# A change to a kernel

A Trainium2 kernel in raw Bass. Each change is traced through the code before it is run; then its result is given, and at the end why.

## The inputs

From the reference program:

~~~python
kernel_name = 'mk_adj_preln_d2_adj_r2_cf561b'
_drawn_inputs = setup_inputs
def setup_inputs(seed: int=0):
    np.random.seed(seed)
    _w = jnp.asarray
    def _rec_inputs():
        import jax
        import jax.numpy as jnp
        _gk = jax.random.key(seed)
        x = 7.22e-05 + 1 * jax.random.normal(jax.random.fold_in(_gk, 1), (4096, 512), jnp.float32)
        _a = jax.random.bernoulli(jax.random.fold_in(_gk, 2), 0.00390625, (4096, 4096))
        _a = jnp.logical_or(_a, jnp.swapaxes(_a, -1, -2))
        _a = jnp.logical_or(_a, jnp.eye(4096, dtype=bool))
        adj = _a.astype(jnp.int32)
        return (x, adj)
    x, adj = _rec_inputs()
    def _L0_gnn_setup():
        import jax, jax.numpy as jnp
        import numpy as np
        N = 4096
        F_IN = 512
        F_OUT = 512
        ALPHA = 0.2
        NEG_INF = -9000000000000000.0
        key = jax.random.key(seed)
        k0, k1, k2, k3, k4 = jax.random.split(key, 5)
        input = jax.random.normal(k0, (N, F_IN), dtype=jnp.float32)
        W = jax.random.normal(k1, (F_IN, F_OUT), dtype=jnp.float32) * np.sqrt(2.0 / (F_IN + F_OUT)).astype(np.float32)
        a1 = jax.random.normal(k2, (F_OUT, 1), dtype=jnp.float32) * 0.05
        a2 = jax.random.normal(k3, (F_OUT, 1), dtype=jnp.float32) * 0.05
        adj = jax.random.randint(k4, (N, N), 0, 2, dtype=jnp.int32)
        return {'input': input, 'adj': adj, 'W': W, 'a1': a1, 'a2': a2}
    _L0_gnn_all = _L0_gnn_setup()
    _L0_gnn_in = {k: v for k, v in _L0_gnn_all.items() if k in ('W', 'a1', 'a2')}
    del _L0_gnn_all
    def _L1_gnn_setup():
        import jax, jax.numpy as jnp
        import numpy as np
        N, D, O = (4096, 512, 512)
        key = jax.random.key(seed)
        ks = jax.random.split(key, 6)
        s = 1.0 / np.sqrt(D)
        x = jax.random.normal(ks[0], (N, D), dtype=jnp.float32)
        adj = jax.random.randint(ks[1], (N, N), 0, 2, dtype=jnp.int32)
        Wf = jax.random.normal(ks[2], (D, D), dtype=jnp.float32) * s
        Wg = jax.random.normal(ks[3], (D, D), dtype=jnp.float32) * s
        W = jax.random.normal(ks[4], (D, O), dtype=jnp.float32) * s
        bf = jnp.zeros((D,), dtype=jnp.float32)
        bg = jnp.zeros((D,), dtype=jnp.float32)
        bW = jnp.zeros((O,), dtype=jnp.float32)
        return {'x': x, 'adj': adj, 'Wf': Wf, 'bf': bf, 'Wg': Wg, 'bg': bg, 'W': W, 'bW': bW}
    _L1_gnn_all = _L1_gnn_setup()
    _L1_gnn_in = {k: v for k, v in _L1_gnn_all.items() if k in ('Wf', 'bf', 'Wg', 'bg', 'W', 'bW')}
    del _L1_gnn_all
    return {'x': x, 'adj': adj, 'L0_gnn_W': _L0_gnn_in['W'], 'L0_gnn_a1': _L0_gnn_in['a1'], 'L0_gnn_a2': _L0_gnn_in['a2'], 'L1_gnn_Wf': _L1_gnn_in['Wf'], 'L1_gnn_bf': _L1_gnn_in['bf'], 'L1_gnn_Wg': _L1_gnn_in['Wg'], 'L1_gnn_bg': _L1_gnn_in['bg'], 'L1_gnn_W': _L1_gnn_in['W'], 'L1_gnn_bW': _L1_gnn_in['bW']}
def setup_inputs(seed=0):
    import zlib
    import numpy as np
    out = dict(_drawn_inputs(seed))
    spreads = {'L1_gnn_bf': (0.0, 0.1), 'L1_gnn_bg': (0.0, 0.419), 'L1_gnn_bW': (0.0, 0.1)}
    factors = {}
    for name, (base, spread) in spreads.items():
        noise = np.random.default_rng([zlib.crc32(name.encode()), seed]).standard_normal(out[name].shape)
        drawn = base * np.exp(spread * noise) if base else spread * noise
        out[name] = jnp.asarray(drawn.astype(out[name].dtype))
    for name, factor in factors.items():
        out[name] = (out[name] * factor).astype(out[name].dtype)
    return out
~~~

## The kernel

This version passes the check below. Parts that the changes do not touch are left out, as marked.

~~~python
from contextlib import ExitStack
import concourse.bass as bass
from concourse import mybir
F32 = mybir.dt.float32
F16 = mybir.dt.float16
BF16 = mybir.dt.bfloat16
I32 = mybir.dt.int32
ALU = mybir.AluOpType
ACT = mybir.ActivationFunctionType
AX_X = mybir.AxisListType.X
P = 128
SLOPE = 0.2
EPS = 1e-5
H_SCALE = 2.0 ** 10
W_SCALE = 2.0 ** 12
Q_SCALE = 2.0 ** 9
S_SCALE = Q_SCALE * H_SCALE
P_SCALE = 2.0 ** 14
MASK = 9e15 * S_SCALE
def graph_layers(nc, x, adj, W0, a1, a2, Wf, bf, Wg, bg, W1, bW, out):
    N, D = x.shape
    NT = N // P
    C = D // P
    NQ = 4
    QW = N // NQ
    JQ = QW // P
    JB = 512
    NJ = N // JB
    BQ = QW // JB
    x1 = nc.dram_tensor("x1_scratch", [N, D], F32, kind="Internal").ap()
    with ExitStack() as ctx:
        def sb(name, shape, dt):
            return ctx.enter_context(nc.sbuf_tensor(name, shape, dt))
        def sem(name):
            return ctx.enter_context(nc.semaphore(name))
        V_hi = sb("V_hi", [P, NT, D], F16)
        V_lo = sb("V_lo", [P, NT, D], F16)
        K = sb("K", [P, 2, C, N], F16)
        adj_sb = sb("adj_sb", [P, 2, QW], I32)
        mask_sb = sb("mask_sb", [P, 2, QW], BF16)
        score = sb("score", [P, N], F32)
        p_nat = sb("p_nat", [P, 2, 2, QW], F16)
        PT = sb("PT", [P, NQ, 2, JQ, P], F16)
# ... lines 44 to 47 left out
        u_row = sb("u_row", [P, D], F32)
# ... lines 49 to 71 left out
        def f32_rows(region):
            return region.bitcast(F32).rearrange("p (c n) -> p c n", n=D)
# ... lines 74 to 77 left out
        W0_16 = pt_flat[:, 2 * C * D:4 * C * D].rearrange("p (s c n) -> p s c n", s=2, c=C)
        w1_f32 = shared[:, 0:C * D].rearrange("p (c n) -> p c n", c=C)
        W1_16 = score[:, C * D:2 * C * D].bitcast(F16).rearrange("p (s c n) -> p s c n", s=2, c=C)
        vecs = f32_rows(adj_sb[:, :, :].rearrange("p a b -> p (a b)"))
# ... lines 82 to 92 left out
        h_f32 = [score[:, C * D + r * D:C * D + (r + 1) * D] for r in range(4)]
        h_halves = [h_nat[:, :, :]] + [t.bitcast(F16).rearrange("p (s n) -> p s n", s=2)
                                       for t in (work[:, :], xres[:, 0, :], xres[:, 1, :])]
        wl = [f32_rows(pt_flat[:, i * 2 * C * D:(i + 1) * 2 * C * D]) for i in range(2)]
        ws = p_nat[:, :, :, :].rearrange("p a b (c n) -> p a (b c) n", n=D)
        sh16 = shared[:, :].bitcast(F16).rearrange("p (m s c n) -> p m s c n", m=2, s=2, c=C)
        M_hi, M_lo = sh16[:, 0, 0], sh16[:, 0, 1]
        q_hi, q_lo = sh16[:, 1, 0], sh16[:, 1, 1]
        ps_o = [ctx.enter_context(nc.psum_tensor(f"ps_o{i}", [P, D], F32)) for i in range(2)]
        ps_q = [ctx.enter_context(nc.psum_tensor(f"ps_q{i}", [P, D], F32)) for i in range(2)]
        ps_s = [ctx.enter_context(nc.psum_tensor(f"ps_s{i}", [P, JB], F32)) for i in range(4)]
        ps_v = [[ps_q[0], ps_q[1], ps_s[3]], [ps_q[0], ps_q[1], ps_o[0]]]
        V1_M, V1_Q = 18, 24
        ps_f, ps_row, ps_col = ps_s[0], ps_s[1], ps_s[2]
        NG = NT // 4
        V_TAIL = 3 * (NG - 1) + 1
        def group_values(g):
            if isinstance(g, int) and g < 2:
                return [(n, n % 3) for n in ((0, 1, 2), (3,))[g]]
            return [(g * 3 + (k - 2), (k + 1) % 3) for k in range(3)]
        def evacuated(g):
            if not isinstance(g, int):
                return group_values(g)
            return {0: [], 1: group_values(0), 2: group_values(1) + group_values(2)}.get(g, group_values(g))
        w0_in = sem("w0_in")
        params_in = sem("params_in")
        x_in = [sem(f"x_in{i}") for i in range(8)]
        xres_in = [sem(f"xres_in{i}") for i in range(2)]
        adj_in = [sem(f"adj_in{i}") for i in range(2)]
        h0_out = [sem(f"h0_out{i}") for i in range(8)]
        h1_out = sem("h1_out")
        pt_in = [sem(f"pt_in{q}") for q in range(NQ)]
        x1_out = [sem(f"x1_out{i}") for i in range(2)]
        y_out = [sem(f"y_out{i}") for i in range(2)]
        w1_in = sem("w1_in")
        wfg_in = sem("wfg_in")
        wt_in = [sem(f"wt_in{i}") for i in range(2)]
        stood = sem("stood")
        consts = sem("consts")
        zeroed = sem("zeroed")
        tick = sem("tick")
        w_split = sem("w_split")
        w_hi_done = sem("w_hi_done")
        picks_done = sem("picks_done")
        spread_out = sem("spread_out")
        spread_used = sem("spread_used")
        u_diag = sem("u_diag")
        u_spread = sem("u_spread")
# ... lines 141 to 156 left out
        v_ready = sem("v_ready")
        v_biased = sem("v_biased")
        v_hi_done = sem("v_hi_done")
        v_lo_done = sem("v_lo_done")
# ... lines 161 to 181 left out
        s_ready = sem("s_ready")
        s_relu = sem("s_relu")
        def at_least(eng, semaphore, value):
            if not isinstance(value, int) or value > 0:
                eng.wait_ge(semaphore, value)
        def query_bank(g, c):
            return (ps_s[c] if isinstance(g, int) and g == 0 else ps_q[c % 2])[:, :]
        def until(eng, semaphore, value):
            if isinstance(value, int):
                at_least(eng, semaphore, value)
            else:
                eng.wait_ge(semaphore, value).then_inc(stood, 1)
        def in_threes(eng, lo, hi, body):
            with eng.Fori(lo // 3, hi // 3, 1) as three:
                for k in range(3):
                    body(three * 3 + k, k)
        def in_pairs(eng, count, body, peeled=1):
            for n in range(2 * peeled):
                body(n, n % 2)
            with eng.Fori(peeled, count // 2 - 1, 1) as pair:
                for r in range(2):
                    body(pair * 2 + r, r)
            body(count - 2, 0)
            body(count - 1, 1)
        def rows(t, n):
            return t[bass.ds(n * P, P), :]
        block = ctx.enter_context(nc.Block())
        @block.sync
        def _(sp):
            def broadcast(v):
                return v.rearrange("(a n) -> a n", a=1).broadcast_to([P, D])
            def load_x(n, r4, g2):
                sp.dma_start(xin[g2][:, r4, :], rows(x, n)).then_inc(x_in[4 * g2 + r4], 16)
# ... lines 215 to 217 left out
            for i, v in enumerate((a1, a2)):
                sp.dma_start(vecs[:, i, :], broadcast(v.rearrange("a b -> (a b)"))).then_inc(w0_in, 16)
            for n in range(4):
                load_x(n + 4, n, 1)
            def group0(g, g2):
                for r in range(4):
                    n = g * 4 + r
                    until(sp, h_hi_done, n + 1)
                    until(sp, h_lo_done, n + 1)
                    if r == 0:
                        until(sp, f_ready, g - 1)
                    sp.dma_start_transpose(K_blocks[:, :, bass.ds(n * P, P)],
                                           h_halves[r].rearrange("p s n -> p (s n)")).then_inc(h0_out[4 * g2 + r], 16)
            def group0_and_x(g, g2):
                group0(g, g2)
                if not (isinstance(g, int) and g >= NG - 2):
                    for r in range(4):
                        load_x(g * 4 + (r + 8), r, g2)
                if isinstance(g, int) and g == 0:
                    for i, v in enumerate((bf, bg)):
                        sp.dma_start(vecs[:, 2 + i, :], broadcast(v)).then_inc(params_in, 16)
                    sp.dma_start(wf_nat, Wf.rearrange("(c p) n -> p c n", p=P)).then_inc(params_in, 16)
                    sp.dma_start(wg_nat, Wg.rearrange("(c p) n -> p c n", p=P)).then_inc(params_in, 16)
            in_pairs(sp, NG, group0_and_x)
            sp.wait_ge(vectors_done, 1)
            def load_adj(n, q, at):
                until(sp, mask_done, at + q - 1)
                sp.dma_start(adj_sb[:, q % 2, :], adj[bass.ds(n * P, P), q * QW:(q + 1) * QW]).then_inc(adj_in[q % 2], 16)
            def transpose_p(q, at):
                until(sp, p_lo_done, at + q + 1)
                until(sp, pv_done, at - NQ + q + 1)
                sp.dma_start_transpose(PT[:, q].rearrange("p s j i -> p (s j) i"),
                                       p_nat[:, q % 2].rearrange("p s n -> p (s n)")).then_inc(pt_in[q], 16)
            def store_x1(n, r):
                until(sp, x1_done, n + 1)
                sp.dma_start(rows(x1, n), xres[:, r, :]).then_inc(x1_out[r], 16)
            def load_xres(n, r, stored):
                if stored is not None:
                    sp.wait_ge(x1_out[r], stored)
                    until(sp, h_done, NT + n - 1)
                sp.dma_start(xres[:, r, :], rows(x, n)).then_inc(xres_in[r], 16)
            def transpose_h1(n):
                until(sp, h_hi_done, NT + n + 1)
                until(sp, h_lo_done, NT + n + 1)
                sp.dma_start_transpose(K_blocks[:, :, bass.ds(n * P, P)],
                                       h_nat[:, :, :].rearrange("p s n -> p (s n)")).then_inc(h1_out, 16)
# ... lines 264 to 273 left out
            def layer0(n, r):
# ... lines 275 to 288 left out
                if isinstance(n, int) and n == 0:
                    sp.wait_ge(v_ready, NT)
                if last:
                    sp.dma_start(vecs[:, 2, :], bW.rearrange("(a n) -> a n", a=1).broadcast_to([P, D])).then_inc(w1_in, 16)
                    sp.dma_start(adj_sb[:, 0, :], adj[0:P, 0:QW]).then_inc(adj_in[0], 16)
                transpose_p(2, n * NQ)
# ... lines 295 to 302 left out
            for n in range(NT - 2, NT):
                store_x1(n, n % 2)
                transpose_h1(n)
            sp.wait_ge(pv_done, NT * NQ)
            for i, w in enumerate((Wf, Wg)):
                sp.dma_start(wl[i], w.rearrange("(c p) n -> p c n", p=P)).then_inc(wfg_in, 16)
            for i in range(2):
                sp.wait_ge(w_split, 2 + i + 1)
                for half in range(2):
                    for c in range(C):
                        sp.dma_start_transpose(sh16[:, i, half, :, c * P:(c + 1) * P],
                                               ws[:, half, c, :]).then_inc(wt_in[i], 16)
            B = NT * NQ
            sp.wait_ge(v_biased, NT)
            sp.dma_start(adj_sb[:, 1, :], adj[0:P, QW:2 * QW]).then_inc(adj_in[1], 16)
            load_adj(0, 2, B)
            load_adj(0, 3, B)
            load_adj(1, 0, B + NQ)
            load_adj(1, 1, B + NQ)
            for r in range(2):
                sp.wait_ge(x1_out[r], NT // 2 * 16)
                sp.wait_ge(h_done, 2 * NT)
                sp.dma_start(xres[:, r, :], x1[r * P:(r + 1) * P, :]).then_inc(xres_in[r], 16)
            def layer1(n, r):
                for q in range(NQ):
                    transpose_p(q, B + n * NQ)
                if not (isinstance(n, int) and n == NT - 1):
                    load_adj(n + 1, 2, B + n * NQ + NQ)
                    load_adj(n + 1, 3, B + n * NQ + NQ)
                if not (isinstance(n, int) and n == 0):
                    m, s = n - 1, 1 - r
                    until(sp, y_final, n)
                    sp.dma_start(rows(out, m), xres[:, s, :]).then_inc(y_out[s], 16)
                if not (isinstance(n, int) and n >= NT - 2):
                    load_adj(n + 2, 0, B + n * NQ + 2 * NQ)
                    load_adj(n + 2, 1, B + n * NQ + 2 * NQ)
                if not (isinstance(n, int) and (n == 0 or n == NT - 1)):
                    m, s = n - 1, 1 - r
                    sp.wait_ge(y_out[s], (m - s) * 8 + 16)
                    sp.dma_start(xres[:, s, :], rows(x1, n + 1)).then_inc(xres_in[s], 16)
            in_pairs(sp, NT, layer1)
            sp.wait_ge(y_final, NT)
            sp.dma_start(rows(out, NT - 1), xres[:, 1, :]).then_inc(y_out[1], 16)
# ... lines 346 to 348 left out
        def _(pool):
# ... lines 350 to 357 left out
            def inverse_deviation(k, tiles, used):
                s = slice(0, tiles)
                until(pool, aggr_done, k + 1)
                nc.gpsimd.tensor_scalar(ve[:, s], mean_var[:, s, 1], EPS, H_SCALE ** -2,
                                        ALU.add, ALU.mult).then_inc(ve_done, 1)
                pool.wait_ge(ve_done, k + 1)
                at_least(pool, h_done, used)
                nc.gpsimd.tensor_tensor(rstd[:, s], ve[:, s], mhalf[:, s], ALU.pow).then_inc(rstd_done, 1)
# ... lines 366 to 371 left out
        def _(act):
            def split_hi(w, hi, loaded, value, done):
                act.wait_ge(loaded, value)
                nc.scalar.mul(hi, w, W_SCALE).then_inc(done, 1)
            def value_hi(n, k):
                act.wait_ge(v_ready, n + 1)
                nc.scalar.activation(V_hi[:, bass.ds(n, 1), :], ps_v[0][k][:, :].rearrange("p (a n) -> p a n", a=1),
                                     ACT.Copy, scale=1.0 / W_SCALE).then_inc(v_hi_done, 1)
            def spread_end(g):
                act.wait_ge(spread_out, g + 1)
                nc.scalar.copy(shared[:, bass.ds(g * D, D)], ps_row[:, :])
                nc.scalar.copy(f1[:, bass.ds(g * 4, 4)], ps_col[:, 0:4]).then_inc(spread_used, 1)
            def take_f(g):
                if not (isinstance(g, int) and g == 0):
                    spread_end(g - 1)
                act.wait_ge(f_ready, g + 1)
                nc.scalar.activation(f_rows, ps_f[0:4, :], ACT.Copy,
                                     scale=1.0 / (H_SCALE * W_SCALE)).then_inc(f_done, 1)
            def group0(g, g2):
                first = isinstance(g, int) and g == 0
                def relu_h(r):
                    n = g * 4 + r
                    if r == 0:
                        act.wait_ge(shift_done, g + 1)
                    at_least(act, h_lo_done, n - 3)
                    nc.scalar.activation(h_f32[r], xin[g2][:, r, :], ACT.Relu, bias=shift[:, r:r + 1],
                                         scale=rstd[:, r:r + 1]).then_inc(h_done, 1)
                def high_half(r):
                    act.wait_ge(h_done, g * 4 + (r + 1))
                    if not first:
                        act.wait_ge(h0_out[4 * (1 - g2) + r], (g - g2) * 8 + 16 * g2)
                    nc.scalar.copy(h_halves[r][:, 0, :], h_f32[r]).then_inc(h_hi_done, 1)
# ... lines 404 to 415 left out
            def mask(q, at):
                act.wait_ge(adj_in[q % 2], at * 8 + 16 * (q // 2 + 1))
                at_least(act, z_done, at + q - 1)
                nc.scalar.activation(mask_sb[:, q % 2, :], adj_sb[:, q % 2, :], ACT.Relu,
                                     bias=mask_bias[:, :], scale=-MASK).then_inc(mask_done, 1)
            def exp_quarter(q, at, scale):
                nc.scalar.activation(score[:, q * QW:(q + 1) * QW], score[:, q * QW:(q + 1) * QW], ACT.Exp,
                                     bias=neg_max[:, :], scale=scale,
                                     accum_out=qsum[:, q:q + 1]).then_inc(exp_done, 1)
            def p_hi(q, at):
                act.wait_ge(exp_done, at + q + 1)
                if q >= 2:
                    act.wait_ge(pt_in[q - 2], at * 4 + 16)
                else:
                    at_least(act, pt_in[q + 2], at * 4)
                nc.scalar.mul(p_nat[:, q % 2, 0, :], score[:, q * QW:(q + 1) * QW], P_SCALE).then_inc(p_hi_done, 1)
            def add_f1(n, q):
                s = slice(q * QW, (q + 1) * QW)
                until(act, z_done, n * NQ + q + 1)
                nc.scalar.activation(score[:, s], score[:, s], ACT.Identity,
                                     bias=f1[:, bass.ds(n, 1)]).then_inc(y_done, 1)
            def relu_out(n, r):
                act.wait_ge(pv_done, n * NQ + NQ)
                act.wait_ge(sum_chain, 2 * n + 2)
                at_least(act, h_used, n)
                nc.scalar.activation(work[:, :], ps_o[r][:, :], ACT.Relu, scale=rinv[:, r:r + 1]).then_inc(o_relu, 1)
            def norm1(n, r):
                act.wait_ge(shift_done, NG + n + 1)
                nc.scalar.activation(work[:, :], xres[:, r, :], ACT.Relu, bias=shift[:, 0:1],
                                     scale=rstd[:, 0:1]).then_inc(h_done, 1)
                act.wait_ge(h_done, NT + n + 1)
                at_least(act, h1_out, n * 16)
                nc.scalar.copy(h_nat[:, 0, :], work[:, :]).then_inc(h_hi_done, 1)
            tail = iter(range(V_TAIL + 3, NT))
            def spare(count=1):
                for _, v in zip(range(count), tail):
                    value_hi(v, v % 3)
# ... lines 453 to 514 left out
            for n in range(NT - 2, NT):
                relu_out(n, n % 2)
                norm1(n, n % 2)
            def value_hi1(n, k):
                act.wait_ge(v_biased, n + 1)
                nc.scalar.copy(V_hi[:, bass.ds(n, 1), :],
                               ps_v[1][k][:, :].rearrange("p (a n) -> p a n", a=1)).then_inc(v_hi_done, 1)
            def weight_hi(i):
                act.wait_ge(wfg_in, 2 * 16)
                if i:
                    act.wait_ge(wt_in[0], 8 * 16)
                nc.scalar.mul(ws[:, 0], wl[i], W_SCALE).then_inc(w_hi_done, 1)
            def query_hi(g):
                for c in range(C):
                    act.wait_ge(q_biased, g * C + c + 1)
                    nc.scalar.copy(q_hi[:, c, :], query_bank(g, c)).then_inc(q_hi_done, 1)
            B = NT * NQ
            def relu_scores(n):
                at = B + n * NQ
                first = isinstance(n, int) and n == 0
                for q in range(NQ):
                    if not first:
                        mask(q, at)
                    act.wait_ge(p_lo_done, at - NQ + q + 1)
                    for b in range(BQ):
                        j = q * BQ + b
                        until(act, s_ready, n * NJ + j + 1)
                        nc.scalar.activation(score[:, j * JB:(j + 1) * JB], ps_s[j % 4][:, :], ACT.Relu,
                                             bias=u[:, bass.ds(n, 1)]).then_inc(s_relu, 1)
                    if first:
                        mask(q, at)
            def layer1(n, r4, queries):
                at = B + n * NQ
                act.wait_ge(sum_chain, 2 * NT + 2 * n)
                act.wait_ge(max_chain, 3 * NT + 2 * n + 2)
                for q in range(2):
                    exp_quarter(q, at, 1.0 / S_SCALE)
                p_hi(0, at)
                for q in range(2, NQ):
                    exp_quarter(q, at, 1.0 / S_SCALE)
                    p_hi(q - 1, at)
                p_hi(3, at)
                if not (isinstance(n, int) and n == NT - 1):
                    relu_scores(n + 1)
                if queries is not None:
                    query_hi(queries)
            in_threes(act, 0, 6, value_hi1)
            weight_hi(0)
            in_threes(act, 6, 12, value_hi1)
            weight_hi(1)
            in_threes(act, 12, V1_M, value_hi1)
            act.wait_ge(m_ready, C)
            for c in range(C):
                nc.scalar.activation(M_hi[:, c, :], ps_s[c][:, :], ACT.Copy, scale=1.0 / W_SCALE).then_inc(m_hi_done, 1)
            in_threes(act, V1_M, V1_Q, value_hi1)
            query_hi(0)
            in_threes(act, V1_Q, NT - 2, value_hi1)
            value_hi1(NT - 2, 0)
            value_hi1(NT - 1, 1)
            act.wait_ge(u_done, NT + 1)
            relu_scores(0)
            with act.Fori(0, NT // 4 - 1, 1) as g:
                for r in range(4):
                    layer1(g * 4 + r, r, g + 1 if r == 2 else None)
            for r in range(4):
                layer1(NT - 4 + r, r, None)
        @block.vector
        def _(dve):
            ticks = [0]
            def ticked(ins):
                ins.then_inc(tick, 1)
                ticks[0] += 1
                return ticks[0]
            def split_lo(w, hi, lo):
                return nc.vector.scalar_tensor_tensor(out=lo, in0=w, scalar=W_SCALE, in1=hi,
                                                      op0=ALU.mult, op1=ALU.subtract)
            def dot(o, a, b, scale, acc):
                return nc.vector.tensor_tensor_reduce(out=o, in0=a, in1=b, scale=scale, scalar=0.0,
                                                      op0=ALU.mult, op1=ALU.add, accum_out=acc)
            def rank_one(pairs):
                t = ticks[0]
                for w, vec, scale, acc in pairs:
                    at_least(dve, tick, t)
                    t = ticked(dot(junk, w, vecs[:, vec, :], scale, acc))
                dve.wait_ge(tick, t)
            def aggregate(k, tiles, bn_count):
                dve.wait_ge(bn_done, bn_count)
                until(dve, rstd_done, k)
                until(dve, shift_done, k)
                for r in range(tiles):
                    last = nc.vector.bn_aggr(mean_var[:, r, :], stats[:, r, :])
                last.then_inc(aggr_done, 1)
            def statistics0(g, g2):
                for r in range(4):
                    dve.wait_ge(x_in[4 * g2 + r], (g - g2) * 8 + 16)
                    nc.vector.bn_stats(stats[:, r, :], xin[g2][:, r, :]).then_inc(bn_done, 1)
                aggregate(g, 4, g * 4 + 4)
            def make_shift(k, tiles):
                s = slice(0, tiles)
                dve.wait_ge(rstd_done, k + 1)
                nc.vector.scalar_tensor_tensor(out=shift[:, s], in0=mean_var[:, s, 0], scalar=-1.0,
                                               in1=rstd[:, s], op0=ALU.mult, op1=ALU.mult).then_inc(shift_done, 1)
            def value_lo(n, k, scale=1.0 / W_SCALE, layer=0):
                dve.wait_ge(v_hi_done, layer * NT + n + 1)
                nc.vector.scalar_tensor_tensor(out=V_lo[:, bass.ds(n, 1), :],
                                               in0=ps_v[layer][k][:, :].rearrange("p (a n) -> p a n", a=1), scalar=scale,
                                               in1=V_hi[:, bass.ds(n, 1), :],
                                               op0=ALU.mult, op1=ALU.subtract).then_inc(v_lo_done, 1)
            def group0(g, g2):
                first = isinstance(g, int) and g == 0
                second = isinstance(g, int) and g == 1
                last = isinstance(g, int) and g == NG - 1
                for r in range(4):
                    if first and r == 2:
                        dve.wait_ge(w0_in, 3 * 16)
                        dve.wait_ge(w_hi_done, 1)
                        split_lo(w_f32, W0_16[:, 0], W0_16[:, 1]).then_inc(w_split, 1)
                    dve.wait_ge(h_hi_done, g * 4 + (r + 1))
                    nc.vector.tensor_tensor(h_halves[r][:, 1, :], h_f32[r], h_halves[r][:, 0, :],
# ... lines 634 to 651 left out
            def weight_vector0(v):
                rank_one([(w_f32[:, c, :], v, W_SCALE, vec_col[:, v, c:c + 1]) for c in range(C)])
            def halve_vectors0():
                w12_f32 = vec_col[:, 0:2, :].rearrange("p v c -> p c v")
                nc.vector.tensor_copy(w12[:, :, 0:2], w12_f32).then_inc(w12_hi, 1)
                dve.wait_ge(w12_hi, 1)
                nc.vector.tensor_tensor(w12[:, :, 2:4], w12_f32, w12[:, :, 0:2], ALU.subtract).then_inc(w12_done, 1)
                nc.vector.tensor_tensor(pick[:, :], ident[:, 0:2], ident[:, 2:4], ALU.add).then_inc(picks_done, 1)
                dve.wait_ge(picks_done, 1)
                nc.vector.tensor_scalar(pick_f2, ones[0:4, :], pick[0:4, 1:2], None, ALU.mult).then_inc(picks_done, 1)
            def vectors1(part):
                dve.wait_ge(params_in, 4 * 16)
# ... lines 664 to 678 left out
            def masked(q, at):
                at_least(dve, p_lo_done, at - NQ + q + 1)
                until(dve, mask_done, at + q + 1)
                s = slice(q * QW, (q + 1) * QW)
                nc.vector.tensor_tensor_reduce(out=score[:, s], in0=shared[:, s], in1=mask_sb[:, q % 2, :], scale=1.0,
                                               scalar=-3e38, op0=ALU.subtract, op1=ALU.max,
                                               accum_out=qmax[:, q:q + 1]).then_inc(z_done, 1)
            def quarters_max():
                return nc.vector.reduce_max(rowmax[:, 0:1], qmax[:, :], AX_X)
            def add_f1(n):
                dve.wait_ge(z_done, n * NQ + 1)
                nc.vector.tensor_scalar(score[:, 0:QW], score[:, 0:QW], f1[:, bass.ds(n, 1)], None,
                                        ALU.add).then_inc(y0_done, 1)
            def leaky(n, q):
                s = slice(q * QW, (q + 1) * QW)
                if q == 0:
                    dve.wait_ge(y0_done, n + 1)
                else:
                    dve.wait_ge(y_done, n * (NQ - 1) + q)
                nc.vector.scalar_tensor_tensor(out=score[:, s], in0=score[:, s], scalar=SLOPE, in1=score[:, s],
                                               op0=ALU.mult, op1=ALU.max).then_inc(leaky_done, 1)
            def p_lo(q, at):
                dve.wait_ge(p_hi_done, at + q + 1)
                nc.vector.scalar_tensor_tensor(out=p_nat[:, q % 2, 1, :], in0=score[:, q * QW:(q + 1) * QW],
                                               scalar=P_SCALE, in1=p_nat[:, q % 2, 0, :],
                                               op0=ALU.mult, op1=ALU.subtract).then_inc(p_lo_done, 1)
            def row_sum(n):
                dve.wait_ge(exp_done, n * NQ + NQ)
                nc.vector.tensor_tensor_reduce(out=qweighed[:, :], in0=qsum[:, :], in1=ones4[:, :],
                                               scale=P_SCALE * H_SCALE, scalar=0.0, op0=ALU.mult, op1=ALU.add,
                                               accum_out=rowsum[:, :]).then_inc(sum_chain, 1)
            def inverse_sum(n, r):
                dve.wait_ge(sum_chain, 2 * n + 1)
                nc.vector.reciprocal(rinv[:, r:r + 1], rowsum[:, :]).then_inc(sum_chain, 1)
            def residual0(n, r):
                dve.wait_ge(o_relu, n + 1)
                dve.wait_ge(xres_in[r], (n - r) * 8 + 16)
                nc.vector.tensor_tensor(xres[:, r, :], xres[:, r, :], work[:, :], ALU.add).then_inc(x1_done, 1)
                dve.wait_ge(x1_done, n + 1)
                nc.vector.bn_stats(stats[:, 0, :], xres[:, r, :]).then_inc(bn_done, 1)
                aggregate(NG + n, 1, n + (NT + 1))
            def products1(n):
                dve.wait_ge(h_hi_done, NT + n + 1)
                nc.vector.tensor_tensor(h_nat[:, 1, :], work[:, :], h_nat[:, 0, :], ALU.subtract).then_inc(h_lo_done, 1)
                dve.wait_ge(h_lo_done, NT + n + 1)
                dot(work[:, :], work[:, :], u_row[:, :], S_SCALE / H_SCALE, dots[:, :]).then_inc(h_used, 1)
                dve.wait_ge(h_used, n + 1)
                nc.vector.tensor_copy(u[:, bass.ds(n, 1)], dots[:, :]).then_inc(u_done, 1)
            tail = iter(range(V_TAIL + 3, NT))
            def spare(count=1):
                for _, v in zip(range(count), tail):
                    value_lo(v, v % 3)
            def layer0(n, r):
# ... lines 732 to 741 left out
                nc.vector.tensor_scalar(rowmax[:, 1:2], rowmax[:, 0:1], f1[:, bass.ds(n, 1)], -1.0,
                                        ALU.add, ALU.mult).then_inc(max_chain, 1)
                leaky(n, 0)
                dve.wait_ge(max_chain, 3 * n + 2)
                nc.vector.scalar_tensor_tensor(out=neg_max[:, :], in0=rowmax[:, 1:2], scalar=SLOPE,
                                               in1=rowmax[:, 1:2], op0=ALU.mult, op1=ALU.min).then_inc(max_chain, 1)
                if not first:
                    inverse_sum(n - 1, 1 - r)
# ... lines 750 to 783 left out
            last_values = [(n, n % 3) for n in range(V_TAIL, V_TAIL + 3)]
            value_lo(*last_values[0])
            dve.wait_ge(spread_used, NG)
            masked(0, 0)
            masked(1, 0)
            value_lo(*last_values[1])
            masked(2, 0)
            value_lo(*last_values[2])
            masked(3, 0)
            spare()
            dve.wait_ge(u_spread, 1)
            nc.vector.tensor_copy(u_row[:, :], ps_row[:, :]).then_inc(u_row_done, 1)
            in_pairs(dve, NT, layer0)
            row_sum(NT - 1)
            inverse_sum(NT - 1, 1)
            dve.wait_ge(w1_in, 2 * 16)
            dve.wait_ge(w_hi_done, 2)
            split_lo(w1_f32, W1_16[:, 0], W1_16[:, 1]).then_inc(w_split, 1)
            t = ticked(nc.vector.tensor_scalar(vecs[:, 2, :], vecs[:, 2, :], H_SCALE, None, ALU.mult))
            dve.wait_ge(tick, t)
            for n in range(NT - 2, NT):
                residual0(n, n % 2)
                make_shift(NG + n, 1)
                products1(n)
            dve.wait_ge(u_done, NT)
            nc.vector.tensor_scalar(u[:, :], u[:, :], bfbg[:, :], None, ALU.add).then_inc(u_done, 1)
            def value1(n, k):
                dve.wait_ge(v_ready, NT + n + 1)
                nc.vector.scalar_tensor_tensor(out=ps_v[1][k][:, :], in0=ps_v[1][k][:, :], scalar=1.0 / W_SCALE,
                                               in1=vecs[:, 2, :], op0=ALU.mult, op1=ALU.add).then_inc(v_biased, 1)
                value_lo(n, k, 1.0, 1)
            def weight_lo(i):
                dve.wait_ge(w_hi_done, 3 + i)
                split_lo(wl[i], ws[:, 0], ws[:, 1]).then_inc(w_split, 1)
            def query_lo(g):
                for c in range(C):
                    dve.wait_ge(q_ready, g * C + c + 1)
                    nc.vector.tensor_scalar(query_bank(g, c), query_bank(g, c), Q_SCALE / (H_SCALE * W_SCALE),
                                            q_bias[:, c:c + 1], ALU.mult, ALU.add).then_inc(q_biased, 1)
                    dve.wait_ge(q_hi_done, g * C + c + 1)
                    nc.vector.tensor_tensor(q_lo[:, c, :], query_bank(g, c), q_hi[:, c, :],
                                            ALU.subtract).then_inc(q_lo_done, 1)
            B = NT * NQ
            def masked1(n):
                at = B + n * NQ
                for q in range(NQ):
                    dve.wait_ge(s_relu, n * NJ + (q + 1) * BQ)
                    until(dve, mask_done, at + q + 1)
                    s = slice(q * QW, (q + 1) * QW)
                    nc.vector.tensor_tensor_reduce(out=score[:, s], in0=score[:, s], in1=mask_sb[:, q % 2, :],
                                                   scale=1.0, scalar=-3e38, op0=ALU.subtract, op1=ALU.max,
                                                   accum_out=qmax[:, q:q + 1]).then_inc(z_done, 1)
                dve.wait_ge(z_done, at + NQ)
                quarters_max().then_inc(max_chain, 1)
                dve.wait_ge(max_chain, 3 * NT + 2 * n + 1)
                nc.vector.tensor_scalar(neg_max[:, :], rowmax[:, 0:1], -1.0 / S_SCALE, None,
                                        ALU.mult).then_inc(max_chain, 1)
            def final(n, r):
                dve.wait_ge(pv_done, B + n * NQ + NQ)
                dve.wait_ge(xres_in[r], NT // 2 * 16 + (n - r) * 8 + 16)
                nc.vector.scalar_tensor_tensor(out=xres[:, r, :], in0=ps_o[r][:, :], scalar=rinv[:, r:r + 1],
                                               in1=xres[:, r, :], op0=ALU.mult, op1=ALU.add).then_inc(y_final, 1)
            def layer1(n, r4, queries):
                for q in range(NQ):
                    p_lo(q, B + n * NQ)
                row_sum(NT + n)
                inverse_sum(NT + n, r4 % 2)
                if not (isinstance(n, int) and n == 0):
                    final(n - 1, (r4 + 1) % 2)
                if not (isinstance(n, int) and n == NT - 1):
                    masked1(n + 1)
                if queries is not None:
                    query_lo(queries)
            in_threes(dve, 0, 6, value1)
            weight_lo(0)
            in_threes(dve, 6, 12, value1)
            weight_lo(1)
            in_threes(dve, 12, V1_M, value1)
            for c in range(C):
                dve.wait_ge(m_hi_done, c + 1)
                nc.vector.scalar_tensor_tensor(out=M_lo[:, c, :], in0=ps_s[c][:, :], scalar=1.0 / W_SCALE,
                                               in1=M_hi[:, c, :], op0=ALU.mult, op1=ALU.subtract).then_inc(m_lo_done, 1)
            in_threes(dve, V1_M, V1_Q, value1)
            query_lo(0)
            in_threes(dve, V1_Q, NT - 2, value1)
            value1(NT - 2, 0)
            value1(NT - 1, 1)
            masked1(0)
            for r in range(4):
                layer1(r, r, 1 if r == 2 else None)
            with dve.Fori(1, NT // 4 - 1, 1) as g:
                for r in range(4):
                    layer1(g * 4 + r, r, g + 1 if r == 2 else None)
            for r in range(4):
                layer1(NT - 4 + r, r, None)
            dve.wait_ge(sum_chain, 2 * 2 * NT)
            final(NT - 1, 1)
        @block.tensor
        def _(pe):
            def product(ps, a_hi, a_lo, b_hi, b_lo, start, stop):
                nc.tensor.matmul(ps, a_hi, b_hi, start=start, stop=False)
                nc.tensor.matmul(ps, a_hi, b_lo, start=False, stop=False)
                return nc.tensor.matmul(ps, a_lo, b_hi, start=False, stop=stop)
            def spread(g):
                pe.wait_ge(f_done, g + 1)
                at_least(pe, spread_used, g)
                nc.tensor.matmul(ps_row[:, :], pick_f2, f_rows, start=True, stop=True)
                for t in range(4):
                    last = nc.tensor.matmul(ps_col[:, t:t + 1], f_rows[:, t * P:(t + 1) * P], pick[0:4, 0:1],
                                            start=True, stop=True)
                last.then_inc(spread_out, 1)
            def values(n, k, layer, W):
                at_least(pe, v_lo_done, layer * NT + n - 2)
                rows_n = bass.ds(n * P, P)
                for c in range(C):
                    done = product(ps_v[layer][k][:, :], K_hi[:, c, rows_n], K_lo[:, c, rows_n], W[:, 0, c, :], W[:, 1, c, :],
                                   c == 0, c == C - 1)
                done.then_inc(v_ready, 1)
            def values0(n, k):
                values(n, k, 0, W0_16)
# ... lines 904 to 940 left out
            def weighted_values(n, r, at):
                for q in range(NQ):
                    pe.wait_ge(pt_in[q], at * 4 + 16)
                    if isinstance(at, int) and at == 0:
                        pe.wait_ge(v_lo_done, (q + 1) * JQ)
                    for j in range(q * JQ, (q + 1) * JQ):
                        last = product(ps_o[r][:, :], PT[:, q, 0, j % JQ, :], PT[:, q, 1, j % JQ, :],
                                       V_hi[:, j, :], V_lo[:, j, :], j == 0, j == NT - 1)
                    last.then_inc(pv_done, 1)
            def layer0(n, r):
                at_least(pe, o_relu, n - 1)
                weighted_values(n, r, n * NQ)
            in_pairs(pe, NT, layer0)
            pe.wait_ge(w_split, 2)
            def values1(n, k):
                pe.wait_ge(h_hi_done, NT + n + 2)
                values(n, k, 1, W1_16)
# ... lines 958 to 971 left out
            def query(g):
                for d in range(C):
                    at_least(pe, q_lo_done, g * C + d - 1 if not isinstance(g, int) or g > 1 or d > 1 else 0)
                    for c in range(C):
                        k = slice(d * P, (d + 1) * P)
                        i = bass.ds(g * D, D)
                        last = product(query_bank(g, d), M_hi[:, c, k], M_lo[:, c, k], K_hi[:, c, i], K_lo[:, c, i],
                                       c == 0, c == C - 1)
                    last.then_inc(q_ready, 1)
            def scores(n, r4, g):
                pe.wait_ge(q_lo_done, g * C + C)
                for j in range(NJ):
                    at_least(pe, s_relu, n * NJ + j - 3)
                    i = slice(r4 * P, (r4 + 1) * P)
                    k = slice(j * JB, (j + 1) * JB)
                    for c in range(C):
                        last = product(ps_s[j % 4][:, :], q_hi[:, c, i], q_lo[:, c, i], K_hi[:, c, k], K_lo[:, c, k],
                                       c == 0, c == C - 1)
                    last.then_inc(s_ready, 1)
            pe.wait_ge(m_lo_done, C)
            query(0)
            in_threes(pe, V1_Q, NT - 2, values1)
            values1(NT - 2, 0)
            pe.wait_ge(h1_out, NT * 16)
            values(NT - 1, 1, 1, W1_16)
            scores(0, 0, 0)
            def layer1(n, r4, g, queries):
                if not (isinstance(n, int) and n == NT - 1):
                    scores(n + 1, (r4 + 1) % 4, g + 1 if r4 == 3 else g)
                if isinstance(n, int) and n == 0:
                    pe.wait_ge(v_lo_done, 2 * NT)
                if queries is not None:
                    query(queries)
                at_least(pe, y_final, n - 1)
                weighted_values(n, r4 % 2, NT * NQ + n * NQ)
            for r in range(4):
                layer1(r, r, 0, 1 if r == 2 else None)
            with pe.Fori(1, NT // 4 - 1, 1) as g:
                for r in range(4):
                    layer1(g * 4 + r, r, g, g + 1 if r == 2 else None)
            for r in range(4):
                layer1(NT - 4 + r, r, NT // 4 - 1, None)
_INS = ['x', 'adj', 'L0_gnn_W', 'L0_gnn_a1', 'L0_gnn_a2', 'L1_gnn_Wf', 'L1_gnn_bf', 'L1_gnn_Wg', 'L1_gnn_bg',
        'L1_gnn_W', 'L1_gnn_bW']
def kernel(**inputs):
# ... lines 1017 to 1022 left out
    for name in _INS:
        a = _np.ascontiguousarray(inputs[name])
        arrays[f"in_{name}_dram"] = a
        args.append(nc.dram_tensor(f"in_{name}_dram", a.shape, _mybir.dt.from_np(a.dtype), kind="ExternalInput").ap())
    out = nc.dram_tensor("out_dram", inputs['x'].shape, _mybir.dt.float32, kind="ExternalOutput").ap()
# ... lines 1028 to 1031 left out
~~~

## The check

Each version is built for the chip and then run in the instruction-level simulator with its race detector on. The run must end, and the outputs must be finite and agree with the reference within bounds. A version can fail by a data race, a semaphore race, a deadlock, NaN or inf, wrong values, a read of memory that it has not written, or a refusal by the build. The simulator fills memory that was never written with NaN and refuses most reads of bytes that still belong to an earlier tile.

## Change 1, to the kernel above

~~~diff
--- before.py
+++ after.py
@@ -102,7 +102,7 @@
         ps_q = [ctx.enter_context(nc.psum_tensor(f"ps_q{i}", [P, D], F32)) for i in range(2)]
         ps_s = [ctx.enter_context(nc.psum_tensor(f"ps_s{i}", [P, JB], F32)) for i in range(4)]
         ps_v = [[ps_q[0], ps_q[1], ps_s[3]], [ps_q[0], ps_q[1], ps_o[0]]]
-        V1_M, V1_Q = 18, 24
+        V1_M, V1_Q, V1_S = 18, 24, 28
         ps_f, ps_row, ps_col = ps_s[0], ps_s[1], ps_s[2]
         NG = NT // 4
         V_TAIL = 3 * (NG - 1) + 1
@@ -124,6 +124,7 @@
         pt_in = [sem(f"pt_in{q}") for q in range(NQ)]
         x1_out = [sem(f"x1_out{i}") for i in range(2)]
         y_out = [sem(f"y_out{i}") for i in range(2)]
+        bw_done = sem("bw_done")
         w1_in = sem("w1_in")
         wfg_in = sem("wfg_in")
         wt_in = [sem(f"wt_in{i}") for i in range(2)]
@@ -313,7 +314,7 @@
                         sp.dma_start_transpose(sh16[:, i, half, :, c * P:(c + 1) * P],
                                                ws[:, half, c, :]).then_inc(wt_in[i], 16)
             B = NT * NQ
-            sp.wait_ge(v_biased, NT)
+            sp.wait_ge(bw_done, 1)
             sp.dma_start(adj_sb[:, 1, :], adj[0:P, QW:2 * QW]).then_inc(adj_in[1], 16)
             load_adj(0, 2, B)
             load_adj(0, 3, B)
@@ -543,6 +544,9 @@
                                              bias=u[:, bass.ds(n, 1)]).then_inc(s_relu, 1)
                     if first:
                         mask(q, at)
+            def late_value(n, i):
+                if isinstance(n, int) and n == 0:
+                    value_hi1(V1_S + i, (V1_S + i) % 3)
             def layer1(n, r4, queries):
                 at = B + n * NQ
                 act.wait_ge(sum_chain, 2 * NT + 2 * n)
@@ -551,9 +555,12 @@
                     exp_quarter(q, at, 1.0 / S_SCALE)
                 p_hi(0, at)
                 for q in range(2, NQ):
+                    late_value(n, q - 2)
                     exp_quarter(q, at, 1.0 / S_SCALE)
                     p_hi(q - 1, at)
+                late_value(n, 2)
                 p_hi(3, at)
+                late_value(n, 3)
                 if not (isinstance(n, int) and n == NT - 1):
                     relu_scores(n + 1)
                 if queries is not None:
@@ -568,12 +575,13 @@
                 nc.scalar.activation(M_hi[:, c, :], ps_s[c][:, :], ACT.Copy, scale=1.0 / W_SCALE).then_inc(m_hi_done, 1)
             in_threes(act, V1_M, V1_Q, value_hi1)
             query_hi(0)
-            in_threes(act, V1_Q, NT - 2, value_hi1)
-            value_hi1(NT - 2, 0)
-            value_hi1(NT - 1, 1)
+            in_threes(act, V1_Q, V1_S - 1, value_hi1)
+            value_hi1(V1_S - 1, (V1_S - 1) % 3)
             act.wait_ge(u_done, NT + 1)
             relu_scores(0)
-            with act.Fori(0, NT // 4 - 1, 1) as g:
+            for r in range(4):
+                layer1(r, r, 1 if r == 2 else None)
+            with act.Fori(1, NT // 4 - 1, 1) as g:
                 for r in range(4):
                     layer1(g * 4 + r, r, g + 1 if r == 2 else None)
             for r in range(4):
@@ -799,19 +807,21 @@
             dve.wait_ge(w1_in, 2 * 16)
             dve.wait_ge(w_hi_done, 2)
             split_lo(w1_f32, W1_16[:, 0], W1_16[:, 1]).then_inc(w_split, 1)
-            t = ticked(nc.vector.tensor_scalar(vecs[:, 2, :], vecs[:, 2, :], H_SCALE, None, ALU.mult))
-            dve.wait_ge(tick, t)
             for n in range(NT - 2, NT):
                 residual0(n, n % 2)
                 make_shift(NG + n, 1)
                 products1(n)
             dve.wait_ge(u_done, NT)
+            nc.vector.tensor_scalar(u_row[:, :], vecs[:, 2, :], H_SCALE, None, ALU.mult).then_inc(bw_done, 1)
             nc.vector.tensor_scalar(u[:, :], u[:, :], bfbg[:, :], None, ALU.add).then_inc(u_done, 1)
-            def value1(n, k):
+            def bias_value(n, k):
                 dve.wait_ge(v_ready, NT + n + 1)
                 nc.vector.scalar_tensor_tensor(out=ps_v[1][k][:, :], in0=ps_v[1][k][:, :], scalar=1.0 / W_SCALE,
-                                               in1=vecs[:, 2, :], op0=ALU.mult, op1=ALU.add).then_inc(v_biased, 1)
+                                               in1=u_row[:, :], op0=ALU.mult, op1=ALU.add).then_inc(v_biased, 1)
+            def value1(n, k):
+                bias_value(n, k)
                 value_lo(n, k, 1.0, 1)
+            dve.wait_ge(bw_done, 1)
             def weight_lo(i):
                 dve.wait_ge(w_hi_done, 3 + i)
                 split_lo(wl[i], ws[:, 0], ws[:, 1]).then_inc(w_split, 1)
@@ -845,7 +855,12 @@
                                                in1=xres[:, r, :], op0=ALU.mult, op1=ALU.add).then_inc(y_final, 1)
             def layer1(n, r4, queries):
                 for q in range(NQ):
+                    v = V1_S + q
+                    if isinstance(n, int) and n == 0:
+                        bias_value(v, v % 3)
                     p_lo(q, B + n * NQ)
+                    if isinstance(n, int) and n == 0:
+                        value_lo(v, v % 3, 1.0, 1)
                 row_sum(NT + n)
                 inverse_sum(NT + n, r4 % 2)
                 if not (isinstance(n, int) and n == 0):
@@ -865,9 +880,8 @@
                                                in1=M_hi[:, c, :], op0=ALU.mult, op1=ALU.subtract).then_inc(m_lo_done, 1)
             in_threes(dve, V1_M, V1_Q, value1)
             query_lo(0)
-            in_threes(dve, V1_Q, NT - 2, value1)
-            value1(NT - 2, 0)
-            value1(NT - 1, 1)
+            in_threes(dve, V1_Q, V1_S - 1, value1)
+            value1(V1_S - 1, (V1_S - 1) % 3)
             masked1(0)
             for r in range(4):
                 layer1(r, r, 1 if r == 2 else None)
@@ -990,11 +1004,12 @@
                     last.then_inc(s_ready, 1)
             pe.wait_ge(m_lo_done, C)
             query(0)
-            in_threes(pe, V1_Q, NT - 2, values1)
-            values1(NT - 2, 0)
+            in_threes(pe, V1_Q, V1_S - 1, values1)
+            values1(V1_S - 1, (V1_S - 1) % 3)
             pe.wait_ge(h1_out, NT * 16)
-            values(NT - 1, 1, 1, W1_16)
             scores(0, 0, 0)
+            for n in range(V1_S, NT):
+                values(n, n % 3, 1, W1_16)
             def layer1(n, r4, g, queries):
                 if not (isinstance(n, int) and n == NT - 1):
                     scores(n + 1, (r4 + 1) % 4, g + 1 if r4 == 3 else g)
~~~

### Trace

1. Hunks in order.
 - Constants: adds `V1_S = 28`.
 - Semaphores: adds `bw_done`.
 - SP: the load into `adj_sb[:, 1, :]` waits on `bw_done` 1 instead of `v_biased` NT.
 - ACT: adds `late_value`, which runs `value_hi1` for 28..31 inside `layer1(0)`. The early value loop stops at 27. The first four `layer1` calls are peeled from the Fori.
 - DVE: the scaled bW row now goes to `u_row` and increments `bw_done`. `bias_value` is split out of `value1`. Values 28..31 move into `layer1(0)` around `p_lo`. The early loop stops at 27.
 - PE: the early loop stops at 27, then `scores(0, 0, 0)`, then `values(n, n % 3, 1, W1_16)` for 28..31.

2. Sizes. N = 4096, D = 512, P = 128, so NT = 32, C = 4, NQ = 4, QW = 1024, JB = 512, NJ = 8, BQ = 2, B = 128. `in_threes(…, 24, 27, …)` runs three = 8 only, giving values 24, 25, 26 with k = 0, 1, 2. Value 27 uses k = 27 % 3 = 0. Values 28..31 use k = 1, 2, 0, 1, which are banks ps_q[1], ps_o[0], ps_q[0], ps_q[1]. Every index occurs exactly once on each of the three engines.

3. Does moving bW into `u_row` destroy something still needed? The last readers of `u_row` are the dots in `products1(30)` and `products1(31)`. They increment `h_used`, which `products1` awaits before the copy that increments `u_done`. `dve.wait_ge(u_done, NT)` precedes the new write. The source `vecs[:, 2, :]` arrived under `dve.wait_ge(w1_in, 2 * 16)`. The first read of `u_row` in `bias_value` follows `dve.wait_ge(bw_done, 1)`. Both operands are fp32 SBUF of shape [P, D], legal on VectorE.

4. Does the earlier SP load clobber a live vector? `vecs` row 2 is the first 512 words of `adj_sb[:, 1, :]`. Its only late reader is the new tensor_scalar, whose completion is `bw_done`. `sp.wait_ge(bw_done, 1)` closes that.

5. PSUM reuse for the late values. `values(n)` waits `v_lo_done >= 32 + n - 2`. For n = 28 that is 58, so value 25 (k = 1) has finished. For 29 it is 59, value 26 (k = 2). For 30 it is 60, value 27 (k = 0). For 31 it is 61, value 28 (k = 1). ps_o[0] is next written by `weighted_values(0, …)` after `pe.wait_ge(v_lo_done, 2 * NT)`. `query(1)` on ps_q comes later in PE order. The banks are protected.

6. Could the new interleaving deadlock? Take `layer1(0)`.
 - DVE `bias_value(28)` needs v_ready 61, from PE after `scores(0)`. PE's j = 7 score needs s_relu 4, from `relu_scores(0)`, which ACT reaches after value 27.
 - DVE `p_lo(0)` needs p_hi_done 129. ACT issues `p_hi(0)` before `late_value(0, 0)`.
 - ACT then needs v_biased 29, already issued by DVE before `p_lo(0)`.
 - Value 29 is biased before `p_lo(1)`. ACT does exp 2, `p_hi(1)`, value_hi 29, exp 3, then `p_hi(2)`, which needs the transpose of quarter 0. SP can issue it once `p_lo(0)` is done and masks 129..132 exist, all of them from `relu_scores(0)`.
 - `late_value(0, 2)` needs v_biased 31, issued before `p_lo(2)`. `p_hi(3)` needs the transpose of quarter 1, after `p_lo(1)`. `late_value(0, 3)` needs v_biased 32, issued before `p_lo(3)`. PE's value 31 needs value_lo 28, long done.
 
 There is no cycle. PE's next `scores(1)` follows value 31, and ACT's `relu_scores(1)` follows `late_value(0, 3)`.

7. Is the stationary/moving data still there when PE issues values 28..31? K_hi and K_lo columns are K data, covered by `pe.wait_ge(h1_out, NT * 16)`. The weights are `W1_16 = score[:, C * D:2 * C * D].bitcast(F16)`, that is score columns 2048..4095. Who writes those columns around then? `relu_scores(0)` writes `score[:, j * JB:(j + 1) * JB]` for j = 0..7. j = 4 covers 2048..2559, and j = 7 covers 3584..4095. So j = 4..7 cover all of W1_16: 2048 fp32 words are 4096 fp16 elements, equal to 2·4·512.

8. What ordered this before? Formerly `values(NT - 1, 1, 1, W1_16)` was issued on PE ahead of `scores(0, 0, 0)`. ACT's relu waits `s_ready`, so every W1_16 read finished before any score write. Matmuls complete in program order, as the Trainium skill's TensorE page states. Now the reads come after the scores.

9. Trace the first conflict. PE runs j = 0..3 with no relu wait. j = 4 waits s_relu 1, j = 5 waits 2, j = 6 waits 3, j = 7 waits 4. After that PE issues `values(28)`, whose waits are v_lo_done 58 (value 25) and nothing on s_relu 5..8. ACT's relu for j = 4 waits s_ready 5, given by the score matmul before `values(28)`, then writes columns 2048..2559, which are the hi weights for c = 0 and 1. No semaphore connects that write with the `values(28)` read of `W[:, 0, c, :]`, in either direction. The same holds for j = 5..7 and values 28, 29 and 30. ACT's waits between them (`mask`, `p_lo_done`) come from SP, DVE or earlier work, never from v_ready 61.

10. Does some other wait order them? Before its q = 2 relus ACT needs `p_lo_done` 127 and mask 1's `adj_in[1]`, both without any tie to the late values. `value_hi1(28)`, the first ACT wait that depends on `values(28)`, stands in `layer1(0)`, after all eight relus. Nothing closes the question.

11. The consequence even if the order fell out one way: value 31 waits v_lo_done 61, hence after value_hi 28 and after every relu, so it reads score bytes as fp16 weights and V rows for that tile are garbage. That value error is certain, but it is met after the unordered access of values 28..30.

12. The remaining place is the ACT peeling. n = 0..3 are ints, and the Fori runs g = 1..6, then 28..31. `until` with ints drops some `stood` increments; no printed line waits on `stood`. The pt_in and adj_in thresholds are unchanged formulas. The partly hidden `layer0` and `group0` do not bear on W1_16 at this point.

13. Weighing: bW move, PSUM banks and the wait cycle all hold. The fault is W1_16 sharing score columns 2048..4095 with the scores of layer 1 row tile 0. ACT writes and PE reads of those bytes are unordered, so the race detector should report first. Wrong values would follow if it did not.

Verdict before the run: it fails with a data race (chance of passing: 3 in 100).

### Result

The version failed with a data race.

~~~text
RaceCondition: Single-core race (core 0)
READ(score) without proper synchronization with prior op WRITE(score) which is Activation instruction #743, but this READ is only synchronized with Activation instructions through #741.
Prior Instruction I-1865 : ACT Activation wait:S[s_ready]>=5 out=[dt.float32@score_set+2048:[[4096, 128], [1, 512]]] in=[dt.float32@ps_s0_set:[[512, 128], [1, 512]], dt.float32@u_set:[[32, 128], [1, 1]], 1, 0] func=ActivationFunctionType.Relu  update:S[s_relu]++1
Current Instruction I-6759 :  PE Matmult wait:S[v_lo_done]>=58 out=[dt.float32@ps_q1_set:[[512, 128], [1, 512]]] in=[dt.float16@score_set+4096:[[8192, 128], [1, 512]], dt.float16@K_set+3584:[[32768, 128], [1, 128]]] start_tensor_calc=True stop_tensor_calc=False tile_size=(128, 128) tile_position=(0, 0) 
~~~

## Trying a fix

Step 9 found this: Activation I-1865, the j = 4 relu, writes `score` from word 2048, and Matmult I-6759, value 28, reads fp16 offset 4096, the same bytes. The late weights need unshared storage; `W0_16` stays free until layer 1's quarter-2 transpose, which must then wait.

~~~diff
--- before.py
+++ after.py
@@ -126,4 +126,5 @@
         y_out = [sem(f"y_out{i}") for i in range(2)]
         bw_done = sem("bw_done")
+        w1_kept = sem("w1_kept")
         w1_in = sem("w1_in")
         wfg_in = sem("wfg_in")
@@ -327,4 +328,6 @@
             def layer1(n, r):
                 for q in range(NQ):
+                    if isinstance(n, int) and n == 0 and q == 2:
+                        sp.wait_ge(v_ready, 2 * NT)
                     transpose_p(q, B + n * NQ)
                 if not (isinstance(n, int) and n == NT - 1):
@@ -579,4 +582,5 @@
             value_hi1(V1_S - 1, (V1_S - 1) % 3)
             act.wait_ge(u_done, NT + 1)
+            act.wait_ge(w1_kept, 1)
             relu_scores(0)
             for r in range(4):
@@ -874,4 +878,7 @@
             in_threes(dve, 6, 12, value1)
             weight_lo(1)
+            dve.wait_ge(w_split, 4)
+            nc.vector.tensor_copy(pt_flat[:, 2 * C * D:4 * C * D],
+                                  score[:, C * D:2 * C * D].bitcast(F16)).then_inc(w1_kept, 1)
             in_threes(dve, 12, V1_M, value1)
             for c in range(C):
@@ -1009,6 +1016,7 @@
             pe.wait_ge(h1_out, NT * 16)
             scores(0, 0, 0)
+            pe.wait_ge(w1_kept, 1)
             for n in range(V1_S, NT):
-                values(n, n % 3, 1, W1_16)
+                values(n, n % 3, 1, W0_16)
             def layer1(n, r4, g, queries):
                 if not (isinstance(n, int) and n == NT - 1):
~~~

The copy follows `weight_lo(1)`, the last reader of `wl[1]`, and `w1_kept` places it before the relus and the late matmuls. SP's wait for `v_ready` 64 keeps transposes 2 and 3 off the copy; value 31 needs only `value_lo(28)`, which follows `p_lo(0)`, so no cycle arises. No SBUF is added, only one semaphore. The risk is a left-out alias of PT or another fault in the reordered tail; neither shows in the printed lines. Chance of passing: 88 in 100.

The patched version passed the check.

The run confirms the placement and the waits in the simulator (not run on a chip); no hunk was tested alone. The patch cures the fault. "`W0_16` stays free" is too wide: `wl[1]` holds Wg there until `weight_lo(1)`. The definition of `pt_flat` is left out, so its overlap with PT is likely. Given up: transpose 2's overlap with value 31. `bias_value(31)` before `p_lo(2)` could replace that wait, though it was not run.

## Why change 1 failed

The Trainium skill's overview decides the case: engines run in parallel and are ordered only by semaphores, so a view shared by two engines needs a wait between its read and the next write. Before the change, PE's program order and the relus' wait on `s_ready` gave it. A chip would be harmed (not run): value 31 must read weights already replaced by scores.

The trace in hindsight. The forecast was right. Steps 7 to 9 decided it: the alias of `W1_16` with `score`, the moved PE order, and the last relu wait of 4 against the fifth relu. Step 11's value error has the same cause and is absent from the patched version, whose late values read `W0_16`. The failing run settles the race only; the absence of a deadlock in step 6 is supported by the patched version, which keeps that interleaving and adds its own waits.

To carry over. When matmuls are moved behind work that releases another engine's writes, find the base buffer of every operand view, and check that a chain of waits puts the moved reads before each write that replaces those bytes. An order alone is not enough: value 31 was ordered against the relus, but after their writes.
